# A change to a kernel

A Trainium2 kernel in raw Bass. Each change is traced through the code before it is run; then its result is given, and at the end why.

## The inputs

From the reference program:

~~~python
kernel_name = 'mk_metaformer_d4_conv_nhwc384_r4_c60a18'
~~~

The reference program's inputs, by name, type and shape:

~~~text
x: float32 [16, 16, 16, 96]
L0_conv_Wqkv: float32 [96, 288]
L0_conv_bqkv: float32 [288]
L0_conv_Wm: float32 [96, 96]
L0_conv_bm: float32 [96]
L0_conv_rel_table: float32 [49, 3]
L0_ffn_W1: float32 [384, 96]
L0_ffn_b1: float32 [384]
L0_ffn_W2: float32 [96, 384]
L0_ffn_b2: float32 [96]
L1_conv_w_qkv: float32 [96, 288]
L1_conv_w_out: float32 [96, 96]
L1_conv_b_out: float32 [96]
L1_ffn_gate_w: float32 [96, 4]
L1_ffn_gate_b: float32 [4]
L1_ffn_w1: float32 [4, 96, 384]
L1_ffn_b1: float32 [4, 384]
L1_ffn_w2: float32 [4, 384, 96]
L1_ffn_b2: float32 [4, 96]
L2_conv_w_pw1: float32 [96, 192]
L2_conv_star_scale: float32 [1]
L2_conv_star_bias: float32 [1]
L2_conv_w1: float32 [2, 8, 24, 24]
L2_conv_b1: float32 [2, 8, 24]
L2_conv_w2: float32 [2, 8, 24, 24]
L2_conv_b2: float32 [2, 8, 24]
L2_conv_w_pw2: float32 [192, 96]
L2_ffn_gate_w: float32 [96, 4]
L2_ffn_gate_b: float32 [4]
L2_ffn_w1: float32 [4, 96, 384]
L2_ffn_b1: float32 [4, 384]
L2_ffn_w2: float32 [4, 384, 96]
L2_ffn_b2: float32 [4, 96]
L3_conv_pwconv1_w: float32 [96, 192]
L3_conv_act1_scale: float32 [1]
L3_conv_act1_bias: float32 [1]
L3_conv_fc1_w: float32 [96, 24]
L3_conv_mlp_scale: float32 [1]
L3_conv_mlp_bias: float32 [1]
L3_conv_fc2_w: float32 [24, 768]
L3_conv_complex_weights: float32 [14, 8, 4, 2]
L3_conv_pwconv2_w: float32 [192, 96]
L3_ffn_gate_w: float32 [96, 4]
L3_ffn_gate_b: float32 [4]
L3_ffn_w1: float32 [4, 96, 384]
L3_ffn_b1: float32 [4, 384]
L3_ffn_w2: float32 [4, 384, 96]
L3_ffn_b2: float32 [4, 96]
~~~

## The kernel

This version passes the check below. Parts that the changes do not touch are left out, as marked.

~~~python
import numpy as np
import concourse.bass as bass
from concourse import mybir
from contextlib import ExitStack
F32 = mybir.dt.float32
F32R = mybir.dt.float32r
ALU = mybir.AluOpType
ACT = mybir.ActivationFunctionType
AX = mybir.AxisListType
P = 128
IMGS, HW, C = 16, 16, 96
TOK = IMGS * HW * HW
TILES = TOK // P
GT = 4
GROUPS = TILES // GT
# ... lines 16 to 18 left out
HID, EXP = 384, 4
# ... lines 20 to 22 left out
WF = HW // 2 + 1
FR = HW * WF
HF = HW * HW // 4
NF = 4
# ... lines 27 to 36 left out
def program(nc, a, out):
    ctx = ExitStack()
    with ctx:
        def sb(name, shape, dt=F32):
            return ctx.enter_context(nc.sbuf_tensor(name, shape, dt))
        def sem(name):
            return ctx.enter_context(nc.semaphore(name))
        PS = ctx.enter_context(nc.psum_tensor("PS", [P, 8, 512], F32))
# ... lines 45 to 50 stand in the diff
        stats = sb("stats", [P, FT, 6])
        msum = sb("msum", [P, FT])
        mdif = sb("mdif", [P, FT])
# ... lines 54 to 77 left out
        PT = sb("PT", [P, HEADS, GTOK])
# ... lines 79 to 116 left out
        H = [sb(f"H{i}", [P, CK, GTOK]) for i in range(2)]
# ... lines 118 to 128 left out
        FDFT = sb("FDFT", [P, 2, 2 * FR])
# ... lines 130 to 136 left out
        SBc = [sb(f"SBc{i}", [P, 2]) for i in range(2)]
# ... lines 138 to 140 left out
        hflat = [H[i][:, :, :].rearrange("p a b -> p (a b)") for i in range(2)]
        WID = (2 * P, MED)
        R, HH = ([hflat[0][:, o:o + GT * w].rearrange("p (t m) -> p t m", t=GT) for w in WID] for o in (0, 1024))
        XP = [hflat[0][:, o:o + 1152].rearrange("p (q i f) -> p q i f", q=4, i=2) for o in (2048, 3200)]
        O1 = hflat[0][:, 4352:4352 + 1152].rearrange("p (q n) -> p q n", q=4)
        Z = hflat[1][:, 4608:4608 + 1152].rearrange("p (q n) -> p q n", q=4)
        CL = hflat[1][:, 0:1152].rearrange("p (q n) -> p q n", q=4)
# ... lines 148 to 154 stand in the diff
        PA = [hflat[1][:, o:o + HEADS * GTOK].rearrange("p (h t) -> p h t", h=HEADS) for o in (3072, 4608)]
        kT = hflat[0][:, 4608:4608 + HEADS * GTOK].rearrange("p (h t) -> p h t", h=HEADS)
        Y1 = [hflat[1][:, o:o + CH * FT * P].rearrange("p (c n) -> p c n", c=CH) for o in (0, CH * FT * P)]
        FX = hflat[0][:, CH * FT * P:CH * FT * P + FT * C].rearrange("p (t c) -> p t c", t=FT)
        FT_BANKS = (slice(0, 2), slice(5, 7))
        YH = hflat[0][:, 0:CH * FT * P].rearrange("p (c n) -> p c n", c=CH)
        EH = hflat[0][0:49, 0:16 * P].rearrange("p (j n) -> p j n", j=16)
        cwx = sb("cwx", [112, 2 * NF])
        RB = sb("RB", [112, 3, 2 * HF])
        CW = Y2[0:NF].rearrange("p t c -> p (t c)")[:, 0:8 * HF]
        CWS = sb("CWS", [P, 8 * HF], F32R)
# ... lines 166 to 177 left out
        RTm = sb("RTm", [C, 2, 2, NF])
        RT = [sb(f"RT{i}", [P, 4, C], F32R) for i in range(2)]
# ... lines 180 to 187 left out
        xu = [sem(f"x_updated{i}") for i in range(8)]
# ... lines 189 to 201 left out
        h_pe, r_a, sq_a, h_v, dft_pe, xf_a, m1_pe, o1_a, m2_pe, z_a = (
            sem(n) for n in ("h_pe", "r_a", "sq_a", "h_v", "dft_pe", "xf_a", "m1_pe", "o1_a", "m2_pe", "z_a"))
        c_v, zx_p, o_v, pp_pe, ps_a, id_pe = (sem(n) for n in ("c_v", "zx_p", "o_v", "pp_pe", "ps_a", "id_pe"))
        cw_pe, cw_a, w_pe, prod_v, y_p, pool_v, f1_pe, rt_a, rt_v, f2_pe, rt_pe, rt_x, le_a = (
            sem(n) for n in ("cw_pe", "cw_a", "w_pe", "prod_v", "y_p", "pool_v", "f1_pe", "rt_a", "rt_v", "f2_pe",
                             "rt_pe", "rt_x", "le_a"))
        cw_v, rt_h, sq_v = sem("cw_v"), sem("rt_h"), sem("sq_v")
        stored, rt_m, gb_p, pad_v = (sem(n) for n in ("stored", "rt_m", "gb_p", "pad_v"))
        block = ctx.enter_context(nc.Block())
        EW, MW = (4, 14, 18), 8
        UB = (0, 1, 2, 3, 6, 0, 1, 2, 3, 6, 0, 1)
# ... lines 213 to 219 stand in the diff
        def xg(g):
            return X[:, ds(g * (GT * C), GT * C)]
        def walk(eng, body, first, lo, hi, last):
# ... lines 223 to 229 left out
        def has(g, n, least=0, most=GROUPS - 1):
            return not isinstance(g, int) or least <= g + n <= most
        def after(eng, s, value):
            if not (isinstance(value, int) and value <= 0):
                eng.wait_ge(s, value)
# ... lines 235 to 244 left out
        PREPS = {0: 7, 2: 9, 3: 9, 4: 9, 5: 9, 6: 9, 7: 7}
# ... lines 246 to 345 left out
        def _(pool):
# ... lines 347 to 350 left out
            def normalise(m, eps, n, have, part, x, xn, turned, done):
# ... lines 352 to 357 left out
                pool.tensor_tensor(m2[:, 0:n], stats[:, 0:n, 2], stats[:, 0:n, 5], ALU.add).then_inc(part, 1)
# ... lines 359 to 361 left out
                pool.tensor_scalar(m2[:, 0:n], m2[:, 0:n], 1.0 / C, eps, ALU.mult, ALU.add).then_inc(part, 1)
                pool.wait_ge(part, 6 * m + 2)
                pool.tensor_tensor(ve[:, 0:n], mdif[:, 0:n], quarter[:, 0:n], ALU.mult).then_inc(part, 1)
                after(pool, turned, m)
                pool.tensor_tensor(xn, x, rows(mean), ALU.subtract).then_inc(part, 1)
                pool.wait_ge(part, 6 * m + 3)
                pool.tensor_tensor(ve[:, 0:n], ve[:, 0:n], m2[:, 0:n], ALU.add).then_inc(part, 1)
# ... lines 369 to 371 left out
                pool.tensor_tensor(xn, xn, rows(rs), ALU.mult).then_inc(done, 1)
            def prep(phase, k, n):
# ... lines 374 to 380 left out
            def moe(phase, k, e):
                def body(g, p):
                    b, n = 8 * e + g, 3 * (8 * e + g)
                    if has(g, 3, 2, PREPS[phase]):
                        prep(phase, k, g + 3)
                    if has(g, 0):
                        pool.wait_ge(gate_v, NGV * b + NGV)
                        after(pool, xu[phase], g)
                        pool.tensor_tensor(GB, G[:].unsqueeze(3).to_broadcast([P, GT, EXP, C]),
                                           B2[e][:].unsqueeze(1).to_broadcast([P, GT, EXP, C]), ALU.mult).then_inc(gb_p, 1)
                        pool.wait_ge(gb_p, n + 1)
                        pool.tensor_tensor(GB[:, :, 0:2, :], GB[:, :, 0:2, :], GB[:, :, 2:4, :], ALU.add).then_inc(gb_p, 1)
                        pool.wait_ge(gb_p, n + 2)
                        pool.tensor_tensor(GB[:, :, 0, :], GB[:, :, 0, :], GB[:, :, 1, :], ALU.add).then_inc(gb_p, 1)
                    if has(g, 1):
                        pool.wait_ge(gate_v, NGV * (b + 1) + 4)
                        pool.tensor_tensor(ex[:, :, :].rearrange("p t e -> p (t e)"), euler[:],
                                           dl[:, :, :].rearrange("p t e -> p (t e)"), ALU.pow).then_inc(gexp_p, 1)
                    if has(g, 0):
                        pool.wait_ge(gb_p, n + 3)
                        pool.wait_ge(comb_v, 4 * b + 4)
                        x = xg(g).rearrange("p (t c) -> p t c", t=GT)
                        pool.tensor_tensor(x, x, GB[:, :, 0, :], ALU.add).then_inc(xu[phase], 1)
                moe_walk(pool, body)
            def mixer2(g, p):
                if has(g, 3, 2, PREPS[4]):
                    prep(4, 3, g + 3)
                if has(g, 0):
                    for j in range(4):
                        pool.wait_ge(z_a, 4 * g + j + 1)
                        after(pool, o_v, 4 * g)
# ... lines 412 to 428 stand in the diff
                ins = pool.memset(PA[i], 0.0)
            ins.then_inc(ms_p, 1)
            for i in range(2):
# ... lines 432 to 439 left out
            prep(2, 1, 0)
# ... lines 441 to 449 left out
        def _(act):
            with nc.allow_non_contiguous_dma(reason="small weights"):
                act.dma_start(ident[:], a["k_ident"]).then_inc(watt, 16)
# ... lines 453 to 464 left out
            def prep_hi(m, p, ups=None):
                act.wait_ge(tp_pe, m + 1)
                if ups is None:
                    after(act, xt_used, m - 1)
                else:
                    act.wait_ge(up_pe, ups)
                act.activation(XH[p][0:C, :], TB, ACT.Copy).then_inc(hi_a, 1)
# ... lines 472 to 475 left out
            def attention(phase, ka):
                bs = 32 if ka == 0 else 64
                def body(g, p):
# ... lines 479 to 481 left out
                    if has(g, 0) and ka == 1:
                        after(act, pv_pe, n)
                        for h in range(2):
                            act.wait_ge(ptp_pe, 3 * g + h + 1)
                            act.activation(PT[:, h, :], bank(h), ACT.Copy).then_inc(pt_a, 1)
# ... lines 487 to 493 left out
                    if has(g, 2):
                        act.wait_ge(q_pe, n + 3)
                        after(act, s_pe, n + 2)
                        act.activation(qT[0:C, :], bank(0, 512, C), ACT.Copy, scale=QSCALE).then_inc(q_a, 1)
# ... lines 498 to 505 left out
                    if has(g, 1):
                        act.wait_ge(xt_used, m + 2)
                        act.activation(V[:].rearrange("p t c -> p (t c)"), bank(2, GT * C), ACT.Copy).then_inc(v_a, 1)
# ... lines 509 to 514 left out
            for q in range(-1, FG):
                if 0 <= q + 1 < FG:
                    for j in range(6):
# ... lines 518 to 520 left out
                        act.activation(Y1[(q + 1) % 2][:, c, u * 3 * P:(u + 1) * 3 * P], bank(j % 3, 3 * P), ACT.Identity,
                                       bias=b1c[:, c:c + 1]).then_inc(y1_a, 1)
                if q + 2 < FG:
                    ffn_hi(q + 2)
                if 0 <= q + 1 < FG:
                    for c in range(CH):
                        act.wait_ge(cl_v, 3 * (q + 1) + c + 1)
                        after(act, fd_pe, 2 * (q + 1))
                        act.activation(YH[:, c, :], Y1[(q + 1) % 2][:, c, :], ACT.Gelu, scale=qs[:, 0:1]).then_inc(ge_a, 1)
# ... lines 530 to 532 left out
            def moe(phase, k, e):
                def gelus(b, p, lo, hi):
                    for c in range(lo, hi):
                        act.wait_ge(up_pe, CK * b + c + 1)
                        after(act, dn_pe, 4 * b - 4)
                        act.activation(H[p][:, c, :], bank(UB[c]), ACT.Gelu, bias=B1[e][:, c:c + 1]).then_inc(gelu_a, 1)
                def body(g, p):
                    if has(g, 1):
                        gelus(8 * e + g + 1, 1 - p, 0, 3)
                    if has(g, 2, 2, PREPS[phase]):
                        prep_hi(8 * k + g + 2, p, CK * (8 * e + g + 1))
                    if has(g, 1):
                        gelus(8 * e + g + 1, 1 - p, 3, CK)
                moe_walk(act, body)
            def mix_relu(kc, k, g):
                s = 8 * kc + g + 1
                if kc == 0:
                    after(act, h_v, 2 * s)
                act.wait_ge(h_pe, s + 1)
                for i in range(2):
                    if i == 1:
                        act.wait_ge(xt_used, 8 * k + g + 2)
# ... lines 555 to 567 stand in the diff
                    j = BY_IMAGE[n]
                    c, i = j // 2, j % 2
                    act.wait_ge(dft_pe, 4 * s + n + 1)
                    if kc == 0:
                        after(act, zx_p, 4 * g)
                    else:
                        after(act, prod_v, 8 * g)
                    if kc == 0:
# ... lines 576 to 595 stand in the diff
                if has(g, 0):
                    for j in range(4):
                        act.wait_ge(m1_pe, 4 * g + j + 1)
                        after(act, m2_pe, 4 * g)
                        act.activation(O1[:, j, :], bank(B1B[j], 2 * FR), ACT.Relu, bias=BB[0][:, j:j + 1]).then_inc(o1_a, 1)
                if has(g, 2, 2, PREPS[4]):
                    prep_hi(24 + g + 2, p)
                if has(g, -1):
                    mix_out(0, g - 1)
                if has(g, 0):
                    for j in range(4):
                        act.wait_ge(m2_pe, 4 * g + j + 1)
                        after(act, o_v, 4 * g)
                        act.activation(Z[:, j, :], bank(B2B[j], 2 * FR), ACT.Identity, bias=BB[1][:, j:j + 1]).then_inc(z_a, 1)
                if has(g, 1):
                    mix_spectrum(0, g, p)
            moe(3, 2, 0)
            mixer_walk(act, mixer2, GROUPS)
            moe(5, 4, 1)
            def routing_relu(i):
                act.wait_ge(f1_pe, i + 1)
                act.activation(hr[:], TB[0:24, 0:2], ACT.Relu, scale=1.0 / (HW * HW)).then_inc(rt_a, 1)
                act.wait_ge(rt_a, 2 * i + 1)
                act.activation(hq[:], hr[:], ACT.Square).then_inc(rt_a, 1)
            def routing_exp(i):
                act.wait_ge(rt_v, 5 * i + 3)
                act.activation(le[:], lg[:], ACT.Exp).then_inc(le_a, 1)
            def routing_hi(i, p):
                act.wait_ge(rt_pe, i + 1)
# ... lines 625 to 635 stand in the diff
                routing_exp(i)
                routing_hi(i, i)
            def mixer3(g, p):
                if has(g, 1, 2):
# ... lines 640 to 657 stand in the diff
        def _(dve):
            for i in range(3):
                dve.memset(GBr[i][:, EXP:], 0.0)
            dve.memset(raw[C:P, :], 0.0).then_inc(ms_v, 1)
            def halves(hi, lo, src, count):
                dve.tensor_copy(hi, src).then_inc(split_v, 1)
                dve.wait_ge(split_v, count + 1)
                dve.tensor_tensor(lo, src, hi.bitcast(F32), ALU.subtract).then_inc(split_v, 1)
            def prep_stats(m, n, prev, this):
                if isinstance(n, int) and n >= GROUPS:
                    dve.wait_ge(this, n - GROUPS + 1)
                    n = n - GROUPS
                elif isinstance(prev, tuple):
                    dve.wait_ge(*prev)
                else:
                    dve.wait_ge(prev, n + 1)
                after(dve, xn_p, m)
                for t in range(GT):
                    ins = dve.bn_stats(stats[:, t, :], xt(n, t))
                ins.then_inc(st_v, 1)
            def prep_lo(m, p, pool=None):
                dve.wait_ge(hi_a, m + 1)
                dve.tensor_tensor(XL[p][0:C, :], TB, XH[p][0:C, :].bitcast(F32), ALU.subtract).then_inc(lo_v, 1)
                if pool is not None:
                    after(dve, f1_pe, pool - 1)
                    dve.tensor_reduce(pl[:, p, :], TB.rearrange("p (i n) -> p i n", i=2), AX.X, ALU.add).then_inc(pool_v, 1)
# ... lines 684 to 699 left out
            def attention(phase, ka, prev):
# ... lines 701 to 706 left out
                def body(g, p):
                    n, m = 8 * ka + g, 8 * ka + g
                    prep = has(g, 3, 2, PREPS[phase])
                    if prep:
                        prep_stats(m + 3, g + 3, prev, upd)
                    if has(g, 1) and ka == 0:
                        dve.wait_ge(s_pe, n + 2)
                        after(dve, tr_v, g + 1)
                        dve.tensor_tensor(sct, scores(0).rearrange("p u t h j -> p (u t) h j"),
                                          BI[:].unsqueeze(1).to_broadcast([P, GT, HEADS, bs]), ALU.add).then_inc(sc_r, 1)
# ... lines 717 to 844 left out
            def zero_rows(e, buffers):
                dve.wait_ge(dn_pe, 4 * GROUPS * (e + 1))
                for b in buffers:
                    ins = dve.memset(b[C:P], 0.0)
                ins.then_inc(pad_v, 1)
# ... lines 850 to 923 left out
            def gating_head(b, m, b_layer):
                dve.wait_ge(xt_used, m + 1)
                dve.tensor_tensor(gs[:], GP.rearrange("p (t e) -> p t e", t=GT),
                                  GBr[b_layer][:].unsqueeze(1).to_broadcast([P, GT, 2 * EXP]), ALU.add).then_inc(gate_v, 1)
                dve.wait_ge(gate_v, NGV * b + 1)
                sc = gs[:, :, 0:EXP]
                dve.tensor_tensor(sc, sc, gs[:, :, EXP:], ALU.add).then_inc(gate_v, 1)
# ... lines 931 to 933 left out
                dve.tensor_tensor(dl[:], sc, smx[:].unsqueeze(2).to_broadcast([P, GT, EXP]), ALU.subtract).then_inc(gate_v, 1)
            def gating_tail(b):
# ... lines 936 to 940 left out
                dve.tensor_reduce(s0[:], ex[:], AX.X, ALU.add).then_inc(gate_v, 1)
# ... lines 942 to 946 left out
                dve.tensor_tensor(cg[:], cg[:], ce[:], ALU.add).then_inc(gate_v, 1)
                dve.wait_ge(gate_v, NGV * b + 7)
                dve.tensor_reduce(rk[:], cg[:], AX.X, ALU.add).then_inc(gate_v, 1)
                dve.wait_ge(gate_v, NGV * b + 8)
                dve.scalar_tensor_tensor(me[:], rk[:], 2.0, ex[:], ALU.is_lt, ALU.mult).then_inc(gate_v, 1)
                dve.wait_ge(gate_v, NGV * b + 9)
                dve.tensor_reduce(s1[:], me[:], AX.X, ALU.add).then_inc(gate_v, 1)
                dve.wait_ge(gate_v, NGV * b + 10)
                dve.scalar_tensor_tensor(s1[:], s0[:], 1e-9, s1[:], ALU.mult, ALU.add).then_inc(gate_v, 1)
# ... lines 956 to 958 left out
                dve.tensor_tensor(G[:], me[:], s0[:].unsqueeze(2).to_broadcast([P, GT, EXP]), ALU.mult).then_inc(gate_v, 1)
# ... lines 960 to 970 left out
            def moe(phase, k, e, pool_next=False):
                def body(g, p):
                    b, m = 8 * e + g, 8 * k + g
                    if has(g, 3, 2, PREPS[phase]):
                        prep_stats(m + 3, g + 3, xu[phase - 1], xu[phase])
                    if has(g, 2, 2, PREPS[phase]):
                        prep_lo(m + 2, p, g + 2 - GROUPS if pool_next and isinstance(g, int) and g + 2 >= GROUPS else None)
                    if has(g, 0):
                        for t in range(2):
                            combine(b, g, t)
                    if has(g, 1):
                        gating_head(b + 1, m + 1, e)
                    if has(g, 0):
                        for t in range(2, GT):
                            combine(b, g, t)
                    if has(g, 1):
# ... lines 987 to 1008 stand in the diff
            def mixer2(g, p):
                m = 24 + g
                prep = has(g, 2, 2, PREPS[4])
# ... lines 1012 to 1018 stand in the diff
                    after(dve, pp_pe, 2 * g)
                    for j in range(4):
                        c, h = j // 2, j % 2
                        if j == 2 and has(g, -1):
                            mix_x(0, g - 1, xu[4])
                        dve.wait_ge(z_a, 4 * g + j + 1)
                        dve.tensor_scalar(CL[:, j, :], Z[:, j, :], LAMBDA, -LAMBDA, ALU.min, ALU.max).then_inc(c_v, 1)
                        dve.wait_ge(c_v, 4 * g + j + 1)
                        dve.wait_ge(zx_p, 4 * g + j + 1)
                        for r in range(2):
                            ins = dve.tensor_tensor(OU[64 * h:64 * h + 64, c, :, r * FR:(r + 1) * FR],
                                                    ZX[64 * r:64 * r + 64, j, :].rearrange("p (i f) -> p i f", i=2),
                                                    CL[64 * r:64 * r + 64, j, :].rearrange("p (i f) -> p i f", i=2), ALU.subtract)
                        ins.then_inc(o_v, 1)
                if has(g, -1) and not has(g, 0):
                    mix_x(0, g - 1, xu[4])
                if isinstance(g, int) and g == 5:
                    expert_weights(2)
# ... lines 1037 to 1045 stand in the diff
                dve.wait_ge(rt_v, 5 * i + 2)
                dve.tensor_tensor(lg[:], L, lmx[:].unsqueeze(1).to_broadcast([C, NF, 2, 2]), ALU.subtract).then_inc(rt_v, 1)
            def routing_norm(i):
                dve.wait_ge(le_a, i + 1)
                dve.tensor_reduce(lsum[:], le[:].rearrange("p f c i -> p c i f"), AX.X, ALU.add).then_inc(rt_v, 1)
                dve.wait_ge(rt_v, 5 * i + 4)
                dve.reciprocal(lrc[:], lsum[:]).then_inc(rt_v, 1)
                dve.wait_ge(rt_v, 5 * i + 5)
                after(dve, rt_pe, i)
                dve.tensor_tensor(RTm[:].rearrange("p c i f -> p f c i"), le[:],
# ... lines 1056 to 1062 stand in the diff
                ins = dve.tensor_copy(CWS[row:row + NF, :], CW[:])
            ins.then_inc(cw_v, 1)
# ... lines 1065 to 1071 stand in the diff
                m = 40 + g
                prep = has(g, 2, 2, PREPS[6])
                def products(order):
# ... lines 1075 to 1105 stand in the diff
        def _(pe):
            def three(o, wh, wl, xh, xl):
                pe.matmul(o, wh, xh, start=True, stop=False)
                pe.matmul(o, wh, xl, start=False, stop=False)
                return pe.matmul(o, wl, xh, start=False, stop=True)
            def prep_turn(m, windows=False, extra=None):
                pe.wait_ge(xn_p, m + 1)
                after(pe, lo_v, m)
                if extra:
                    after(pe, *extra)
                for t in range(GT):
                    o = TB[:, t * P:(t + 1) * P]
                    if windows:
                        o = o.rearrange("p (h r c) -> p r h c", h=2, r=8)
                    ins = pe.transpose(o, XN[:, t, :], ident[:])
                ins.then_inc(tp_pe, 1)
            def weight_sums():
                pe.wait_ge(wt_v, 3)
                pe.matmul(PS[:, 3, 0:FG], onesf[0:C, :], gsum[0:C, 0:FG], start=True, stop=True)
                pe.matmul(PS[:, 4, 0:FG], onesf[:], gsum2[:, 0:FG], start=True, stop=True).then_inc(wt_pe, 1)
# ... lines 1126 to 1132 left out
            def ffn_up(q, j):
# ... lines 1134 to 1139 left out
                pe.matmul(bank(j % 3, 3 * P), w, FL[:, us], start=False, stop=True).then_inc(fu_pe, 1)
            def attention(phase, ka):
                wh, wl = WAh[ka], WAl[ka]
                bs = 32 if ka == 0 else 64
                def body(g, p):
                    n, m = 8 * ka + g, 8 * ka + g
                    more = has(g, 1)
                    if ka == 0 and isinstance(g, int) and g == GROUPS - 1:
                        pe.wait_ge(q_a, GROUPS)
                        pe.wait_ge(k_a, GROUPS)
# ... lines 1150 to 1152 left out
                    if more:
                        pe.wait_ge(q_a, n + 2)
                        pe.wait_ge(k_a, n + 2)
                        for t in range(GT):
                            for w in range(P // bs):
                                rows, ts = slice(w * bs, (w + 1) * bs), slice(t * P + w * bs, t * P + (w + 1) * bs)
# ... lines 1159 to 1168 left out
                    if has(g, 0):
# ... lines 1170 to 1174 left out
                        weights = PT if ka == 1 else PA[p]
# ... lines 1176 to 1191 left out
                    if more:
                        xh, xl = XH[1 - p], XL[1 - p]
                        for t in range(GT):
                            ts = slice(t * P, (t + 1) * P)
# ... lines 1196 to 1272 left out
            def moe(phase, k, e, busy):
# ... lines 1274 to 1287 left out
                def gate(b, p):
                    after(pe, gate_v, NGV * b - NGV + 1)
                    for t in range(GT):
                        ts, o = slice(t * P, (t + 1) * P), 2 * t * EXP
# ... lines 1292 to 1294 left out
                def down(b, g, p, t):
                    Y = bank(4 + t % 2, EXP * C)
                    if t == 0:
                        if isinstance(g, int) and g == 0:
                            pe.wait_ge(xu[phase - 1], GROUPS)
# ... lines 1300 to 1337 left out
            def mix_h(kc, k, g, p):
                m = 8 * k + g
                pe.wait_ge(lo_v, m + 2)
                for t in range(GT):
                    ts = slice(t * P, (t + 1) * P)
                    ins = three(PS[:, HB[kc][t // 2], (t % 2) * WID[kc]:(t % 2 + 1) * WID[kc]], XH[1 - p][0:C, ts], XL[1 - p][0:C, ts],
                                PWh[kc][:], PWl[kc][:])
                    if t == 1:
                        ins.then_inc(h_pe, 1)
                ins.then_inc(xt_used, 1)
            def mix_dft(kc, g, images=BY_IMAGE):
                s = 8 * kc + g + 1
# ... lines 1350 to 1361 stand in the diff
                        ins.then_inc(dft_pe, 1)
# ... lines 1363 to 1372 stand in the diff
                    if kc == 1:
                        pe.wait_ge(y_p, 4 * g + 2 * i + 2)
# ... lines 1375 to 1383 stand in the diff
                s = 8 * kc + g
                pe.wait_ge(ps_a, 2 * s + 2)
                for kk in range(2):
                    o = bank(IB[kc], GT * C).rearrange("p (i k c) -> p k i c", i=2, k=2)[:, kk]
                    for n in range(3 - kc):
                        if kc == 0:
                            w, x = GDFT[:, n, kk * P:(kk + 1) * P], PSs[:, :, n * C:(n + 1) * C]
                        else:
                            w, x = GD3[:, n * (1 + kk), :], PF3[:, :, n * C:(n + 1) * C]
                        ins = pe.matmul(o, w, x, start=n == 0, stop=n == 2 - kc)
                ins.then_inc(id_pe, 1)
            def block_mlp(w, src, banks, done, g=0):
                for j in range(4):
                    if banks[j] == IB[0] and w == 0:
                        after(pe, o_v, 4 * g - 1)
                    pe.matmul(bank(banks[j], 2 * FR), BW[w][:, j, :], src[:, j], start=True, stop=True).then_inc(done, 1)
            def mixer2(g, p):
# ... lines 1401 to 1405 left out
                if has(g, 0):
                    pe.wait_ge(xf_a, 4 * g + 4)
                    block_mlp(0, XP[p].rearrange("p q i f -> p q (i f)"), B1B, m1_pe, g)
                if has(g, -1):
                    if has(g, 1):
                        pe.wait_ge(r_a, 2 * (g + 1) + 1)
                    pe.wait_ge(o_v, 4 * g)
                    mix_channels(0, g - 1)
                if has(g, 0):
                    if has(g, 1):
                        pe.wait_ge(r_a, 2 * (g + 1) + 2)
# ... lines 1417 to 1419 left out
                if has(g, -1):
                    if not has(g, 0):
                        pe.wait_ge(xu[4], GROUPS - 1)
                    mix_tokens(0, g - 1)
                if has(g, 1):
                    mix_dft(0, g)
            pe.wait_ge(xu[3], GROUPS)
            pe.wait_ge(split_v, 14)
            mixer_walk(pe, mixer2, GROUPS)
            pe.wait_ge(split_v, 18)
            moe(5, 4, 1, IB[0])
# ... lines 1431 to 1437 stand in the diff
            def route_logits(i):
                pe.wait_ge(rt_v, 5 * i + 1)
                for f in range(NF):
                    for c in range(2):
                        n = 16 + (f * 2 + c) * 2
                        w = f * MED + c * C
                        ins = pe.matmul(TB[:, n:n + 2], fc2[:, w:w + C], hh[:], start=True, stop=True)
                ins.then_inc(f2_pe, 1)
# ... lines 1446 to 1452 stand in the diff
                route_in(i, i)
                route_logits(i)
# ... lines 1455 to 1496 stand in the diff
    col = np.arange(32)
    same = ((i[:, None] % 32) // 16 == col[None, :] // 16).astype(np.float64)
    k["k_bm0"], k["k_bm1"] = same, (same - 1) * BIG
# ... lines 1500 to 1570 left out
~~~

## The check

Each version is built for the chip and then run in the instruction-level simulator with its race detector on. The run must end, and the outputs must be finite and agree with the reference within bounds. A version can fail by a data race, a semaphore race, a deadlock, NaN or inf, wrong values, a read of memory that it has not written, or a refusal by the build. The simulator fills memory that was never written with NaN and refuses most reads of bytes that still belong to an earlier tile.

## Change 1, to the kernel above

~~~diff
--- before.py
+++ after.py
@@ -45,6 +45,7 @@
         def bank(i, n=512, rows=P):
             return PS[0:rows, i, 0:n]
         TB = bank(7, 512, C)
+        RTB = bank(3, 4 * C, NF)
         GP = PS[:, 4, EXP * C:EXP * C + GT * 2 * EXP]
         X = sb("X", [P, TILES * C])
         ident = sb("ident", [P, P])
@@ -148,7 +149,7 @@
         ZX = hflat[1][:, 1152:2304].rearrange("p (q n) -> p q n", q=4)
         XF = [hflat[0][0:C, o:o + 1024].rearrange("p (c r i f) -> p c r i f", c=2, r=2, i=2) for o in (2048, 3200)]
         HA = hflat[0][:, 4352:4352 + GT * MED].rearrange("p (t m) -> p t m", t=GT)
-        OF = hflat[1][:, 2304:2304 + 1024].rearrange("p (c i n) -> p c i n", c=2, i=2)
+        OF = [hflat[1][:, o:o + 1024].rearrange("p (c i n) -> p c i n", c=2, i=2) for o in (2304, 3840)]
         PF3 = hflat[1][:, 3456:3456 + 384].rearrange("p (i n) -> p i n", i=2)
         OU = hflat[1][:, 2304:2304 + 1152].rearrange("p (c i n) -> p c i n", c=2, i=2)
         PSs = hflat[1][:, 3456:3456 + 576].rearrange("p (i n) -> p i n", i=2)
@@ -213,7 +214,8 @@
         NGV = 13
         NWFFT = 6 + 2 + 4 + 5 + 2 * (8 + 4) + 5
         BY_IMAGE = (0, 2, 1, 3)
-        DB, PB, IB = ((0, 4, 6, 5), (6, 0, 4, 2)), ((5, 1), (6, 4)), (3, 5)
+        DB, PB, IB = (0, 4, 6, 5), (5, 1), (3, 2)
+        WB, SB3, PB3, CWB = (0, 1, 0, 1), (6, 4), 5, (0, 1, 2, 6)
         HB, B1B, B2B = ((1, 2), (4, 5)), (3, 0, 6, 4), (0, 6, 2, 1)
         def xt(g, t):
             return X[:, ds(g * (GT * C) + t * C, C)]
@@ -412,17 +414,22 @@
                         pool.tensor_tensor(ZX[:, j, :], Z[:, j, :], XP[p][:, j, :, :].rearrange("p i f -> p (i f)"), ALU.add)\
                             .then_inc(zx_p, 1)
             def mixer3(g, p):
-                if has(g, 0):
-                    for n, j in enumerate(BY_IMAGE):
+                def sums(order):
+                    for n in order:
+                        j = BY_IMAGE[n]
                         pool.wait_ge(prod_v, 2 * (4 * g + n) + 2)
-                        pool.wait_ge(pp_pe, 16 + 2 * g)
-                        o = OF[0:C, j // 2, j % 2, :].rearrange("p (e r n) -> p e r n", e=2, r=2)
+                        pool.wait_ge(pp_pe, 14 + 2 * g)
+                        o = OF[p][0:C, j // 2, j % 2, :].rearrange("p (e r n) -> p e r n", e=2, r=2)
                         for r in range(2):
                             ins = pool.tensor_tensor(o[:, :, r, :], MA[:, j, r, :].rearrange("p (e n) -> p e n", e=2),
                                                      MB[:, j, 1 - r, :].rearrange("p (e n) -> p e n", e=2), ALU.add)
                         ins.then_inc(y_p, 1)
+                if has(g, 0):
+                    sums((0, 1))
                 if has(g, 3, 2, PREPS[6]):
                     prep(6, 5, g + 3)
+                if has(g, 0):
+                    sums((2, 3))
             prep(0, 0, 0)
             prep(0, 0, 1)
             for i in range(2):
@@ -555,13 +562,14 @@
                     ts = slice(2 * i, 2 * i + 2)
                     act.activation(R[kc][:, ts, :], bank(HB[kc][i], 2 * WID[kc]).rearrange("p (t m) -> p t m", t=2), ACT.Relu)\
                        .then_inc(r_a, 1)
-                    if kc == 1:
-                        act.wait_ge(r_a, 2 * s + i + 1)
-                        act.activation(R[kc][:, ts, :], R[kc][:, ts, :], ACT.Square).then_inc(sq_a, 1)
-                        act.wait_ge(sq_a, 4 * g + 4 + 2 * i + 1)
-                        after(act, h_v, 2 * s)
-                        act.activation(HH[kc][:, ts, :], R[kc][:, ts, :], ACT.Identity, bias=SBc[kc][:, 1:2],
-                                       scale=SBc[kc][:, 0:1]).then_inc(sq_a, 1)
+            def mix_star(g, i):
+                ts = slice(2 * i, 2 * i + 2)
+                act.wait_ge(r_a, 2 * (8 + g + 1) + i + 1)
+                act.activation(R[1][:, ts, :], R[1][:, ts, :], ACT.Square).then_inc(sq_a, 1)
+                act.wait_ge(sq_a, 4 * g + 4 + 2 * i + 1)
+                after(act, h_v, 2 * (8 + g + 1))
+                act.activation(HH[1][:, ts, :], R[1][:, ts, :], ACT.Identity, bias=SBc[1][:, 1:2], scale=SBc[1][:, 0:1])\
+                   .then_inc(sq_a, 1)
             def mix_spectrum(kc, g, p, order=(0, 1, 2, 3)):
                 s = 8 * kc + g + 1
                 for n in order:
@@ -576,20 +584,20 @@
                         for h in range(2):
                             for r in range(2):
                                 ins = act.activation(XP[1 - p][64 * r:64 * r + 64, 2 * c + h, i, :],
-                                                     PS[64 * h:64 * h + 64, DB[kc][j], r * FR:(r + 1) * FR], ACT.Copy)
+                                                     PS[64 * h:64 * h + 64, DB[j], r * FR:(r + 1) * FR], ACT.Copy)
                         ins.then_inc(xf_a, 1)
                     else:
                         act.activation(XF[1 - p][:, c, :, i, :],
-                                       bank(DB[kc][j], 4 * HF, C).rearrange("p (r f) -> p r f", r=2), ACT.Copy).then_inc(xf_a, 1)
+                                       PS[0:C, SB3[i], 4 * c * HF:4 * (c + 1) * HF].rearrange("p (r f) -> p r f", r=2), ACT.Copy).then_inc(xf_a, 1)
             def mix_out(kc, g):
                 s = 8 * kc + g
                 for i in range(2):
                     act.wait_ge(pp_pe, 2 * s + i + 1)
                     after(act, id_pe, s)
                     if kc == 0:
-                        act.activation(PSs[0:C, i, :], bank(PB[kc][i], 3 * C, C), ACT.Copy).then_inc(ps_a, 1)
+                        act.activation(PSs[0:C, i, :], bank(PB[i], 3 * C, C), ACT.Copy).then_inc(ps_a, 1)
                     else:
-                        act.activation(PF3[:, i, :], bank(PB[kc][i], 2 * C), ACT.Copy).then_inc(ps_a, 1)
+                        act.activation(PF3[:, i, :], PS[:, PB3, 2 * i * C:2 * (i + 1) * C], ACT.Copy).then_inc(ps_a, 1)
             def mixer2(g, p):
                 if has(g, 1):
                     mix_relu(0, 3, g)
@@ -625,11 +633,11 @@
                 after(act, w_pe, 4 * (i - 1))
                 for row in (0, 64):
                     ins = act.activation(RT[p][row:row + NF, :, :].rearrange("p q c -> p (q c)"),
-                                         TB[0:NF, 128:128 + 4 * C], ACT.Copy)
+                                         RTB, ACT.Copy)
                 ins.then_inc(rt_h, 1)
             for j in range(4):
                 act.wait_ge(cw_pe, j + 1)
-                act.activation(CW[:, 2 * j * HF:2 * (j + 1) * HF], bank(j, 2 * HF, NF), ACT.Copy,
+                act.activation(CW[:, 2 * j * HF:2 * (j + 1) * HF], bank(CWB[j], 2 * HF, NF), ACT.Copy,
                                scale=-1.0 if j == 3 else 1.0).then_inc(cw_a, 1)
             for i in range(2):
                 routing_relu(i)
@@ -640,18 +648,21 @@
                     routing_exp(g + 1)
                 if has(g, 1):
                     mix_relu(1, 5, g)
+                    mix_star(g, 0)
+                if has(g, 2, 2, PREPS[6]):
+                    prep_hi(40 + g + 2, p)
+                if has(g, -1):
+                    mix_out(1, g - 1)
+                if has(g, 1):
+                    mix_star(g, 1)
                 if has(g, 1, 2):
                     routing_hi(g + 1, 1 - p)
-                if has(g, -1):
-                    mix_out(1, g - 1)
-                if has(g, 2, 2, PREPS[6]):
-                    prep_hi(40 + g + 2, p)
                 if has(g, 1):
-                    mix_spectrum(1, g, p, (0, 1))
+                    mix_spectrum(1, g, p, (0,))
                 if has(g, 2, 2):
                     routing_relu(g + 2)
                 if has(g, 1):
-                    mix_spectrum(1, g, p, (2, 3))
+                    mix_spectrum(1, g, p, (1, 2, 3))
             mixer_walk(act, mixer3, GROUPS)
             moe(7, 6, 2)
         @block.vector
@@ -987,22 +998,22 @@
                         gating_tail(b + 1)
                 moe_walk(dve, body)
             moe(3, 2, 0)
-            def mix_h(kc, g):
-                s = 8 * kc + g + 1
-                after(dve, dft_pe, 4 * s)
+            def mix_h(g):
+                after(dve, dft_pe, 4 * g + 4)
                 for i in range(2):
                     ts = slice(2 * i, 2 * i + 2)
-                    if kc == 1:
-                        dve.wait_ge(sq_a, 4 * g + 4 + 2 * i + 2)
-                        dve.tensor_tensor(HA[:, 2 * i, :], HH[1][:, 2 * i, :], HH[1][:, 2 * i + 1, :], ALU.add)
-                        dve.tensor_tensor(HA[:, 2 * i + 1, :], HH[1][:, 2 * i, :], HH[1][:, 2 * i + 1, :], ALU.subtract)\
-                           .then_inc(h_v, 1)
-                    if kc == 0:
-                        dve.wait_ge(r_a, 2 * s + i + 1)
-                        dve.tensor_tensor(R[kc][:, ts, :], R[kc][:, ts, :], R[kc][:, ts, :], ALU.mult).then_inc(sq_v, 1)
-                        dve.wait_ge(sq_v, 2 * s + i + 1)
-                        dve.tensor_scalar(HH[0][:, ts, :], R[0][:, ts, :], SBc[0][:, 0:1], SBc[0][:, 1:2], ALU.mult, ALU.add)\
-                           .then_inc(h_v, 1)
+                    dve.wait_ge(r_a, 2 * g + 2 + i + 1)
+                    dve.tensor_tensor(R[0][:, ts, :], R[0][:, ts, :], R[0][:, ts, :], ALU.mult).then_inc(sq_v, 1)
+                    dve.wait_ge(sq_v, 2 * g + 2 + i + 1)
+                    dve.tensor_scalar(HH[0][:, ts, :], R[0][:, ts, :], SBc[0][:, 0:1], SBc[0][:, 1:2], ALU.mult, ALU.add)\
+                       .then_inc(h_v, 1)
+            def mix_halves(g, i):
+                s = 8 + g + 1
+                dve.wait_ge(dft_pe, 4 * s)
+                dve.wait_ge(sq_a, 4 * g + 4 + 2 * i + 2)
+                upper, lower = HH[1][:, 2 * i, :], HH[1][:, 2 * i + 1, :]
+                dve.tensor_tensor(HA[:, 2 * i, :], upper, lower, ALU.add)
+                dve.tensor_tensor(HA[:, 2 * i + 1, :], upper, lower, ALU.subtract).then_inc(h_v, 1)
             def mix_x(kc, g, upd):
                 dve.wait_ge(id_pe, 8 * kc + g + 1)
                 dve.tensor_tensor(xg(g), xg(g), bank(IB[kc], GT * C), ALU.add).then_inc(upd, 1)
@@ -1012,7 +1023,7 @@
                 if has(g, 3, 2, PREPS[4]):
                     prep_stats(m + 3, g + 3, xu[3], xu[4])
                 if has(g, 1):
-                    mix_h(0, g)
+                    mix_h(g)
                 if prep:
                     prep_lo(m + 2, p)
                 if has(g, 0):
@@ -1037,9 +1048,10 @@
             zero_rows(0, [PSs])
             mixer_walk(dve, mixer2, GROUPS)
             moe(5, 4, 1, pool_next=True)
-            def routing(i):
+            def routing_star(i):
                 dve.wait_ge(rt_a, 2 * i + 2)
                 dve.tensor_scalar(hh[:], hq[:], msb[:, 0:1], msb[:, 1:2], ALU.mult, ALU.add).then_inc(rt_v, 1)
+            def routing_max(i):
                 dve.wait_ge(f2_pe, i + 1)
                 L = TB[:, 16:16 + 4 * NF].rearrange("p (f c i) -> p f c i", f=NF, c=2)
                 dve.tensor_reduce(lmx[:], L.rearrange("p f c i -> p c i f"), AX.X, ALU.max).then_inc(rt_v, 1)
@@ -1056,7 +1068,7 @@
                                   lrc[:].unsqueeze(1).to_broadcast([C, NF, 2, 2]), ALU.mult).then_inc(rt_m, 1)
             def routing_out(i, p):
                 dve.wait_ge(rt_h, i + 1)
-                dve.tensor_tensor(RT[p][32:32 + NF, :, :].rearrange("p q c -> p (q c)"), TB[0:NF, 128:128 + 4 * C],
+                dve.tensor_tensor(RT[p][32:32 + NF, :, :].rearrange("p q c -> p (q c)"), RTB,
                                   RT[p][0:NF, :, :].rearrange("p q c -> p (q c)").bitcast(F32), ALU.subtract).then_inc(rt_x, 1)
             dve.wait_ge(cw_a, 4)
             for row in (0, 32):
@@ -1065,7 +1077,8 @@
             dve.wait_ge(cw_v, 1)
             dve.tensor_tensor(CWS[64:64 + NF, :], CW[:], CWS[0:NF, :].bitcast(F32), ALU.subtract).then_inc(cw_v, 1)
             for i in range(2):
-                routing(i)
+                routing_star(i)
+                routing_max(i)
                 routing_norm(i)
                 routing_out(i, i)
             def mixer3(g, p):
@@ -1075,31 +1088,35 @@
                     for n in order:
                         j = BY_IMAGE[n]
                         c, i = j // 2, j % 2
-                        W = bank(j, 8 * HF, C).rearrange("p (k r f) -> p k r f", k=2, r=2)
+                        W = bank(WB[n], 8 * HF, C).rearrange("p (k r f) -> p k r f", k=2, r=2)
                         dve.wait_ge(w_pe, 4 * g + n + 1)
                         dve.wait_ge(xf_a, 32 + 4 * g + n + 1)
                         after(dve, y_p, 4 * g)
                         dve.tensor_tensor(MA[:, j, :, :], XF[p][:, c, :, i, :], W[:, 0], ALU.mult).then_inc(prod_v, 1)
                         dve.tensor_tensor(MB[:, j, :, :], XF[p][:, c, :, i, :], W[:, 1], ALU.mult).then_inc(prod_v, 1)
                 if has(g, 1, 2):
+                    routing_max(g + 1)
+                if has(g, 3, 2, PREPS[6]):
+                    prep_stats(m + 3, g + 3, xu[5], xu[6])
+                if has(g, 1, 2):
                     routing_norm(g + 1)
-                if has(g, 1):
-                    mix_h(1, g)
                 if has(g, 0):
                     products((0, 1))
+                if has(g, 1):
+                    mix_halves(g, 0)
+                if prep:
+                    prep_lo(m + 2, p, g + 2 if has(g, 2, 2) else None)
+                if has(g, 0):
+                    products((2, 3))
+                if has(g, 1):
+                    mix_halves(g, 1)
+                if has(g, -1):
+                    mix_x(1, g - 1, xu[6])
                 if has(g, 1, 2):
                     routing_out(g + 1, 1 - p)
-                if has(g, 0):
-                    products((2, 3))
-                if has(g, -1):
-                    mix_x(1, g - 1, xu[6])
-                if prep:
-                    prep_lo(m + 2, p, g + 2 if has(g, 2, 2) else None)
-                if has(g, 3, 2, PREPS[6]):
-                    prep_stats(m + 3, g + 3, xu[5], xu[6])
                 if has(g, 2, 2):
-                    routing(g + 2)
-            zero_rows(1, [OF])
+                    routing_star(g + 2)
+            zero_rows(1, OF)
             mixer_walk(dve, mixer3, GROUPS)
             moe(7, 6, 2)
         @block.tensor
@@ -1350,12 +1367,10 @@
                 for j in images:
                     c, i = j // 2, j % 2
                     pe.wait_ge(h_v, 2 * s + i + 1)
-                    if kc == 0 and DB[0][j] in B2B[0:2]:
-                        after(pe, z_a, 4 * g + 1 + B2B.index(DB[0][j]))
-                    if kc == 1 and j in BY_IMAGE[2:]:
-                        after(pe, prod_v, 8 * g + 2 * BY_IMAGE.index(j) - 2)
+                    if kc == 0 and DB[j] in B2B[0:2]:
+                        after(pe, z_a, 4 * g + 1 + B2B.index(DB[j]))
                     if kc == 1:
-                        spectrum = bank(DB[1][j], 4 * HF, C).rearrange("p (r e n) -> p e r n", r=2, e=2)
+                        spectrum = PS[0:C, SB3[i], 4 * c * HF:4 * (c + 1) * HF].rearrange("p (r e n) -> p e r n", r=2, e=2)
                         for half_ky in range(2):
                             ins = pe.matmul(spectrum[:, half_ky], HA[:, 2 * i + half_ky, c * C:(c + 1) * C], FD3[:, half_ky, :],
                                             start=True, stop=True)
@@ -1363,10 +1378,10 @@
                         continue
                     for kk in range(2):
                         w = WID[kc] // 2
-                        ins = pe.matmul(bank(DB[kc][j], 2 * FR, w), HH[kc][:, 2 * i + kk, c * w:(c + 1) * w], FDFT[:, kk, :],
+                        ins = pe.matmul(bank(DB[j], 2 * FR, w), HH[kc][:, 2 * i + kk, c * w:(c + 1) * w], FDFT[:, kk, :],
                                         start=kk == 0, stop=kk == 1)
                     ins.then_inc(dft_pe, 1)
-            def mix_channels(kc, g):
+            def mix_channels(kc, g, p=0):
                 if isinstance(g, int) and g == 0:
                     pe.wait_ge(pad_v, kc + 1)
                 for i in range(2):
@@ -1375,9 +1390,9 @@
                     for n in range(3 - kc):
                         for c in range(2):
                             if kc == 0:
-                                o, w = PS[0:C, PB[0][i], n * C:(n + 1) * C], OU[:, c, i, n * C:(n + 1) * C]
+                                o, w = PS[0:C, PB[i], n * C:(n + 1) * C], OU[:, c, i, n * C:(n + 1) * C]
                             else:
-                                o, w = PS[:, PB[1][i], n * C:(n + 1) * C], OF[:, c, i, n * P:(n + 1) * P]
+                                o, w = PS[:, PB3, (2 * i + n) * C:(2 * i + n + 1) * C], OF[p][:, c, i, n * P:(n + 1) * P]
                             ins = pe.matmul(o, w, PO[kc][:, c, :], start=c == 0, stop=c == 1)
                     ins.then_inc(pp_pe, 1)
             def mix_tokens(kc, g):
@@ -1431,7 +1446,7 @@
             pe.wait_ge(xu[5], GROUPS)
             cwv = cwx[:].rearrange("p (f r) -> p f r", r=2)
             for j in range(4):
-                pe.matmul(bank(j, 2 * HF, NF), cwv[:, :, j // 2], RB[:, (0, 1, 2, 2)[j], :], start=True, stop=True).then_inc(cw_pe, 1)
+                pe.matmul(bank(CWB[j], 2 * HF, NF), cwv[:, :, j // 2], RB[:, (0, 1, 2, 2)[j], :], start=True, stop=True).then_inc(cw_pe, 1)
             def route_in(i, p):
                 pe.wait_ge(pool_v, i + 1)
                 pe.matmul(TB[0:24, 0:2], fc1[:], pl[:, p, :], start=True, stop=True).then_inc(f1_pe, 1)
@@ -1446,7 +1461,7 @@
             def route_turn(i):
                 pe.wait_ge(rt_m, i + 1)
                 for q in range(4):
-                    ins = pe.transpose(TB[0:NF, 128 + q * C:128 + (q + 1) * C], RTm[:, q // 2, q % 2, :], ident[0:C, 0:C])
+                    ins = pe.transpose(RTB[:, q * C:(q + 1) * C], RTm[:, q // 2, q % 2, :], ident[0:C, 0:C])
                 ins.then_inc(rt_pe, 1)
             for i in range(2):
                 after(pe, rt_x, i)
@@ -1455,42 +1470,42 @@
                 route_turn(i)
             pe.wait_ge(cw_v, 2)
             def mixer3(g, p):
+                def weights(order):
+                    for n in order:
+                        pe.matmul(bank(WB[n], 8 * HF, C), RT[p][:, BY_IMAGE[n], :], CWS[:], start=True, stop=True).then_inc(w_pe, 1)
                 if has(g, 1):
                     if has(g, 0):
-                        pe.wait_ge(xf_a, 32 + 4 * g + 2)
-                    if isinstance(g, int):
-                        after(pe, xu[6], g - 1)
+                        pe.wait_ge(xf_a, 32 + 4 * g + 4)
                     mix_h(1, 5, g, p)
                 if has(g, 0):
                     pe.wait_ge(rt_x, g + 1)
                     pe.wait_ge(xf_a, 32 + 4 * g + 4)
                     after(pe, prod_v, 8 * g)
-                    for j in BY_IMAGE:
-                        pe.matmul(bank(j, 8 * HF, C), RT[p][:, j, :], CWS[:], start=True, stop=True).then_inc(w_pe, 1)
+                    weights((0, 1))
+                if has(g, 2, 2, PREPS[6]):
+                    prep_turn(40 + g + 2, False, (rt_v, 5 * (g + 1 if has(g, 1) else GROUPS - 1) + 3))
                 if has(g, 1, 2):
                     route_turn(g + 1)
                 if has(g, -1):
                     if has(g, 1):
-                        pe.wait_ge(r_a, 2 * (8 + g + 1) + 1)
-                    mix_channels(1, g - 1)
-                    if has(g, 1):
                         pe.wait_ge(r_a, 2 * (8 + g + 1) + 2)
-                    else:
+                    mix_channels(1, g - 1, 1 - p)
+                if has(g, 0):
+                    pe.wait_ge(prod_v, 8 * g + 4)
+                    weights((2, 3))
+                if has(g, -1):
+                    if not has(g, 0):
                         pe.wait_ge(xu[6], g - 1)
                     mix_tokens(1, g - 1)
-                if has(g, 2, 2, PREPS[6]):
-                    prep_turn(40 + g + 2, False, (rt_x, g + 2 if has(g, 2, 2, 8) else GROUPS))
-                if has(g, 1):
-                    mix_dft(1, g, BY_IMAGE[:2])
                 if has(g, 2, 2):
                     route_in(g + 2, p)
                 if has(g, 1):
-                    mix_dft(1, g, BY_IMAGE[2:])
+                    mix_dft(1, g)
                 if has(g, 2, 2):
                     route_logits(g + 2)
             mixer_walk(pe, mixer3, GROUPS)
             pe.wait_ge(split_v, 22)
-            moe(7, 6, 2, -1)
+            moe(7, 6, 2, IB[1])
 def shape_constants():
     k = {"k_ident": np.eye(P)}
     i = np.arange(P)
~~~

### Trace

1. The diff, in order:
   - RTB names bank 3 rows 0:4 for the routing transposes, formerly in TB (bank 7).
   - OF becomes two buffers of hflat[1], 2304:3328 and 3840:4864.
   - The bank tables change: DB, PB and IB are flattened with IB[1] = 2, and WB = (0,1,0,1), SB3 = (6,4), PB3 = 5 and CWB = (0,1,2,6) are new.
   - Pool mixer3 splits `sums` and waits `pp_pe` at 14+2g.
   - ACT splits `mix_star` out of `mix_relu`, and reads SB3 and PB3.
   - ACT mixer3 is reordered.
   - DVE splits `mix_halves`, `routing_star` and `routing_max`, is reordered, and zeroes both OF buffers.
   - PE `mix_dft` and `mix_channels` write SB3 and PB3. Weights go out in two pairs, `prep_turn` waits on `rt_v`, and some `xu[6]` and `prod_v` waits go.
   - The last moe gets IB[1].

2. OF space and padding. PF3 is 3456:3840, so 2304:3328 and 3840:4864 miss it and each other. `zero_rows(1, OF)` memsets rows 96:128 of both after `dn_pe` 64, when no down matmul reads H[1]. The increment sits on the second memset, and the Trainium skill (PSUM page) gives VectorE's queue as strict FIFO. Before group 0's channels PE waits `y_p`, which Pool raises after its wait on `prod_v`, and DVE's products are queued after the memsets. The padding is written before its first read. The definitions of MA and MB are left out, so their overlap with the second buffer cannot be formed.

3. Does Pool overwrite OF too early? Group g writes OF[g%2], last read by `mix_channels` of g-2. `pp_pe` is 16 after mixer2 and 16+2(g-1) = 14+2g after group g-2. For g=0 the value 14 has passed, for g=3 it is 20, and for g=7 it is 28. PE reads with `1 - p` for group g-1, the matching parity. The wait `pool.wait_ge(pp_pe, 14 + 2 * g)` closes it.

4. Does bank 2 lose its guard with `after(pe, xu[6], g - 1)` gone? `mix_tokens(1, g-1)` overwrites what `mix_x(g-2)` reads. At g=3, PE first passes `pe.wait_ge(prod_v, 8 * g + 4)` = 28. That is reached by DVE's products (0,1) of group 3, queued after `mix_x(1)` of the preceding trip. At g=8, `xu[6]` at 7 says mix_x(6) is done. Closed by those two waits.

5. Weights in banks 0 and 1. n=0,1 wait `prod_v` 8g, so all of group g-1's products have been read. n=2,3 reuse the banks after 8g+4, the two products each of n=0 and n=1. Sound.

6. Routing and TB. `rt_v` counts star 5i+1, max 5i+2, lg 5i+3, then two in `routing_norm`. `prep_turn` at g=0 waits 8, met by the initial routing of i=1. At g=3 it waits 23, from `routing_max(4)` at the head of that DVE trip. At g=7 it waits 38, already met. TB's logits are therefore read before the turn overwrites them. `route_turn(g+1)` writes RTB after PE's wait `rt_x` g+1, so RTB's last reader is done. CWB avoids bank 3. No read precedes its write.

7. Can the reordered queues lock? In a middle trip g=3:
   - DVE runs max(4), ACT exp(4), DVE norm(4).
   - PE goes through mix_h, weights (0,1), prep_turn, then route_turn.
   - DVE takes products (0,1); `mix_halves(g,0)` needs only `mix_star(g,0)`.
   - ACT prep_hi needs the turn already queued, and mix_out needs channels(2).
   - PE weights (2,3) need products (0,1).
   - `route_in` needs prep_lo, queued on DVE before products (2,3).
   - `mix_dft` needs both halves.

   The first trip g=-1 has only mix_h, star, halves, dft and spectrum. At g=8, `mix_out`, `mix_channels`, `mix_tokens` and `mix_x` remain. No cycle appears.

8. Banks 4 and 5 between mix_h and their later tenants. HB[1] = (4,5). Channels enter bank 5 only after `r_a` 2(8+g+1)+2, both ReLUs' reads. The next mix_h follows `mix_tokens`, which waits `ps_a` 2s+2. Bank 4's spectrum follows `h_v`, and the next mix_h waits `xf_a` 32+4g+4. The tenants are ordered between uses.

9. Are two engines kept apart within one use of bank 6? `mix_dft` walks j = 0, 2, 1, 3. For j=0 (c=0, i=0) the target is bank 6, columns 0:256, then `dft_pe` 4s+1. For j=2 (c=1, i=0) it is bank 6 again, columns 256:512. The only wait before j=2's matmuls is `pe.wait_ge(h_v, 2 * s + i + 1)` with i=0, the value already met for j=0. ACT's n=0 read needs only `act.wait_ge(dft_pe, 4 * s + n + 1)` and then reads bank 6 rows 0:96. Nothing orders that read against j=2's write to the same bank and quadrants. The old table (6,0,4,2) gave each j its own bank. Bank 4 repeats the pattern with j=1 and j=3.

10. The same question for bank 5. `mix_channels` with i=0 fills columns 0:192 and increments `pp_pe`. With i=1 it waits `y_p` 4(g-1)+4, a Pool count not tied to ACT, and writes 192:384. `mix_out` reads columns 0:192 after `pp_pe` 2s+1. No wait of PE on `ps_a` lies between the two halves; in mixer3 PE waits on `ps_a` only in `mix_tokens`. The old banks 6 and 4 kept the halves apart.

11. Would disjoint columns excuse it? The Trainium skill's page on PSUM says that a TensorE write and a ScalarE read in one bank and quadrant at the same time raise a collision even at disjoint columns, and that the hardware does not arbitrate. It asks for guarding by bank and quadrant. Three other multi-step PSUM handoffs printed here use one bank per increment: HB for ReLU, PB in mixer2, CWB for the routing filters.

12. The first trip already exposes step 9: at g=-1, PE writes j=0 then j=2 back to back while ACT is released by the first. Step 10 begins at g=1. Addresses never overlap, so values would stay right in a checker that compares bytes only, which leaves some chance of a pass. Semaphore counts, buffers and queue order hold. The expected first failure is the unordered PE write and ACT read in bank 6, with bank 5 next.

Verdict before the run: it fails with a data race (chance of passing: 40 in 100).

### Result

The version failed with a data race.

~~~text
PsumBankConflict: PSUM bank conflict (core 0): Activation READ(PS) and the earlier PE WRITE(PS) both use PSUM bank 6, partitions 0-31, and nothing orders them: the earlier instruction is PE instruction #3878 and engine Activation is only synchronized with PE instructions through #3876.
Prior Instruction I-12110 :  PE Matmult out=[dt.float32@PS_set+3392:[[4096, 96], [128, 2], [1, 64]]] in=[dt.float32@sg2_set+128:[[288, 128], [1, 128]], dt.float32@H0_set+4640:[[6144, 128], [1, 96]]] start_tensor_calc=True stop_tensor_calc=True tile_size=(128, 128) tile_position=(0, 0)  update:S[dft_pe]++1
Current Instruction I-3693 : ACT Activation wait:S[dft_pe]>=33 out=[dt.float32@H0_set+2048:[[6144, 96], [256, 2], [1, 128]]] in=[dt.float32@PS_set+3072:[[4096, 96], [1, 256]], 0, 1, 0] func=ActivationFunctionType.Copy  update:S[xf_a]++1
~~~

## Trying a fix

Step 9 found it: ACT, released by `dft_pe` at 33, reads bank 6 from offset 3072 while PE #3878 writes from 3392; only PE #3876 is ordered. Step 10 is the same slip in bank 5. Each shared bank needs ACT to wait for its last writer.

~~~diff
--- before.py
+++ after.py
@@ -576,5 +576,5 @@
                     j = BY_IMAGE[n]
                     c, i = j // 2, j % 2
-                    act.wait_ge(dft_pe, 4 * s + n + 1)
+                    act.wait_ge(dft_pe, 4 * s + (n + 1 if kc == 0 else n // 2 * 2 + 2))
                     if kc == 0:
                         after(act, zx_p, 4 * g)
@@ -593,5 +593,5 @@
                 s = 8 * kc + g
                 for i in range(2):
-                    act.wait_ge(pp_pe, 2 * s + i + 1)
+                    act.wait_ge(pp_pe, 2 * s + (i + 1 if kc == 0 else 2))
                     after(act, id_pe, s)
                     if kc == 0:
~~~

Banks 6, 4 and 5 are now read only after both of their writing halves, and the printed waits before the next tenants stay. PE reaches each second half without needing ACT's first read: both `h_v` waits of one pair are equal, and `y_p` comes from the preceding group. No cycle appears. The remaining risk is a fault the first one hid, such as the second OF buffer against MA and MB, whose definitions are left out. Chance of passing: 80 in 100.

The patched version passed the check.

The pass bears out that the pairwise waits cure the bank 6 fault; no chip ran the patched version. Bank 5's line was not tested alone. ACT gives up copying a first half while PE writes the second. "only PE #3876 is ordered" is false: PE is ordered through #3876. "Each shared bank needs ACT to wait for its last writer" is too strict: a wait of PE for ACT's first read, between the halves, would order them too. `MA` and `MB` stayed a guess at left-out lines.

## Why change 1 failed

The rule that decides is the one in the Trainium skill's PSUM page: a TensorE write and a ScalarE read in one bank and quadrant at the same time collide even at disjoint columns, and the reader mostly gets wrong data; the checker reports such a pair when nothing orders them. Before change 1, the table (6, 0, 4, 2) gave each j its own bank. A chip would raise the collision error where the two overlap in time; the failing version was not run on one.

The trace in hindsight. Steps 9 and 12 decided it and hold: the bank, both engines, the missing wait and the first trip.

Step 7 is false in "The first trip g=-1 has only mix_h, star, halves, dft and spectrum": `has(g, 3, 2, PREPS[6])` also holds there (2 ≤ 2 ≤ 9), so Pool runs `prep(6, 5, g + 3)` and DVE `prep_stats`, besides the ReLU. Step 7's "`mix_halves(g,0)` needs only `mix_star(g,0)`" also leaves out `dve.wait_ge(dft_pe, 4 * s)`, which the preceding group's `mix_dft` meets. Step 9's "needs only" leaves out `after(act, prod_v, 8 * g)`, a count raised by DVE that is skipped at g=-1 and does not order PE's write. Step 10's "not tied to ACT" is too wide: `y_p` follows `prod_v`, whose products wait for ACT's earlier `xf_a` counts, but it does not follow ACT's read of bank 5. Step 1 says that `IB` is flattened, but it was already a flat pair and only `IB[1]` changes, from 5 to 2. None of these alters the outcome.

The result settles step 12's doubt: for this PE write and ACT read the checker compares the PSUM bank and partitions, not bytes. Step 10's bank 5 showed in no run, since the first failed before it and the patched version orders it too; the printed code supports the hazard. Step 2's remark on `MA` and `MB` rested on left-out lines, and the patched version's run met no fault there.

To carry over. When a change packs outputs that had separate PSUM banks into one, check that a reader released by the first part's increment is ordered against the matmuls still writing the later parts in the same quadrants, even at disjoint columns.
